# A change to a kernel

A Trainium2 kernel in raw Bass. Each change is traced through the code before it is run; then its result is given, and at the end why.

## The inputs

From the reference program:

~~~python
kernel_name = 'mk_seq_postln_d1_jaxref_r4_234f24'
~~~

The reference program's inputs, by name, type and shape:

~~~text
L0_attn_x: float32 [8, 512, 256]
L0_attn_Wq: float32 [256, 256]
L0_attn_Wk: float32 [256, 256]
L0_attn_Wv: float32 [256, 512]
L0_attn_Wg: float32 [256, 512]
L0_attn_Wo: float32 [512, 256]
L0_attn_gn_weight: float32 [128]
L0_ffn_w_gate: int32 [768, 256]
L0_ffn_w_up: int32 [768, 256]
L0_ffn_w_down: int32 [256, 768]
~~~

## The kernel

This version passes the check below. Parts that the changes do not touch are left out, as marked.

~~~python
from contextlib import ExitStack
import numpy as np
import concourse.bass as bass
from concourse import mybir
F32 = mybir.dt.float32
F32R = mybir.dt.float32r
I32 = mybir.dt.int32
ALU = mybir.AluOpType
ACT = mybir.ActivationFunctionType
P = 128
D = 256
KD = D // P
H = 4
DK = 64
DV = 128
V = H * DV
HID = 768
HB = HID // P
SEQ = 512
TS = SEQ // P
EPS = 1e-5
ROPE_BASE = 10000.0
SCALE = float(np.float32(1.0 / 127.0))
X1T_LAG, DOWN_LAG = 3, 6
FFN_LAG = 4
def rope_tables():
    f32 = np.float32
    inv_freq = (f32(1.0) / np.power(f32(ROPE_BASE), np.arange(0, DK, 2, dtype=f32) / f32(DK))).astype(f32)
    angle = np.outer(np.arange(SEQ, dtype=f32), inv_freq).astype(f32)
    cos, sin = np.cos(angle).astype(np.float64), np.sin(angle).astype(np.float64)
    gamma = 1.0 - np.exp2(-5.0 - np.arange(H))
    steps = np.arange(SEQ) - SEQ // 2
    decay = np.stack([gamma ** steps[:, None] * DK ** -0.5, gamma ** -steps[:, None]], 1)
    wave = np.stack([np.stack([cos, cos], 1), np.stack([-sin, sin], 1)], 1)
    full = decay[:, None, :, :, None, None] * wave[:, :, None, None]
    full = full.reshape(TS, P, 2, 2 * H * DK).transpose(1, 0, 2, 3)
    return np.ascontiguousarray(full.astype(f32))
def build_block(nc, xT, x, w_proj, w_o, gn, w_ffn, rope, out):
    tokens = x.shape[0]
    NT = tokens // P
    NSEQ = NT // TS
    LAST = NT + DOWN_LAG + 1
    FIRST_LOOP = 2
    with ExitStack() as ctx:
        def sb(name, shape, dt=F32):
            return ctx.enter_context(nc.sbuf_tensor(name, shape, dt))
        def bank(name):
            return ctx.enter_context(nc.psum_tensor(name, [P, 512], F32))
        def sem(name):
            return ctx.enter_context(nc.semaphore(name))
# ... lines 51 to 56 left out
        NF = KD * 2 * HID + HB * D
        wf_int = sb("wf_int", [P, NF], I32)
        wp_raw = wf_int[:, 0:3 * KD * 512].bitcast(F32).rearrange("p (c k n) -> p c k n", c=3, k=KD)
        wf_hi = sb("wf_hi", [P, NF], F32R)
        wf_lo = sb("wf_lo", [P, NF], F32R)
# ... lines 62 to 70 left out
        def ffn_part(c):
            return slice(c * NF // 3, (c + 1) * NF // 3)
        def gate_up(w, k, kind, hb):
            at = (k * 2 + kind) * HID + hb * P
            return w[:, at:at + P]
        def down_w(w, hb):
            at = KD * 2 * HID + hb * D
            return w[:, at:at + D]
        xT_raw = sb("xT_raw", [P, 2, KD, 2 * P])
        xT_hi = sb("xT_hi", [P, 2, KD, 2 * P], F32R)
        xT_lo = sb("xT_lo", [P, 2, KD, 2 * P], F32R)
        x_sb = sb("x_sb", [P, 4, D])
        rot_c = sb("rot_c", [P, 512])
        rot_s = sb("rot_s", [P, 512])
        qk = sb("qk", [P, 2, 512])
        kT = sb("kT", [P, 2, 2, P])
        qT = sb("qT", [P, 2, 2, 2, P])
        v_sb = sb("v_sb", [P, 2, V])
        g_sb = sb("g_sb", [P, 2, V])
        attn = sb("attn", [P, 2, H, P])
        state = sb("state", [P, 2, DV])
        sq = sb("sq", [P, P])
        ms = sb("ms", [P, 2, H])
        ms_eps = sb("ms_eps", [P, 2, H])
        rms = sb("rms", [P, 2, H])
        y = sb("y", [P, V])
        yT_hi = sb("yT_hi", [P, V], F32R)
        yT_lo = sb("yT_lo", [P, V], F32R)
        z1 = sb("z1", [P, D])
        st1 = sb("st1", [P, 6])
        mv1 = sb("mv1", [P, 2])
        ve1 = sb("ve1", [P, 1])
        rs1 = sb("rs1", [P, 1])
        x1 = sb("x1", [P, 4, D])
        x1_late = sb("x1_late", [P, 4, D])
        x1T_hi = sb("x1T_hi", [P, 2, KD, 2 * P], F32R)
        x1T_lo = sb("x1T_lo", [P, 2, KD, 2 * P], F32R)
        act_g = sb("act_g", [P, 2, 2 * P])
        h_full = sb("h_full", [P, 2, 2 * P])
        h_hi = sb("h_hi", [P, 2, HB, 2 * P], F32R)
        h_lo = sb("h_lo", [P, 2, HB, 2 * P], F32R)
        z2 = sb("z2", [P, D])
        st2 = sb("st2", [P, 6])
        mv2 = sb("mv2", [P, 2])
        ve2 = sb("ve2", [P, 1])
        rs2 = sb("rs2", [P, 1])
        x2 = sb("x2", [P, 2, D])
        b_rows = [bank("b_rows0"), bank("b_rows1")]
        b_turn = bank("b_turn")
        b_score = bank("b_score")
        b_o = bank("b_o")
        b_state = bank("b_state")
        b_ffn = [bank("b_ffn0"), bank("b_ffn1")]
        wp_in = [sem(f"wp_in{c}") for c in range(3 * KD)]
        wo_in, gn_in = sem("wo_in"), sem("gn_in")
        wf_in = [sem(f"wf_in{c}") for c in range(3)]
        rope_in = [sem(f"rope_in{t}") for t in range(TS)]
        xT_in = [sem(f"xT_in{r}") for r in range(2)]
        x_in = [sem(f"x_in{r}") for r in range(2)]
        consts = sem("consts")
        wp_high, wp_split = sem("wp_high"), sem("wp_split")
        wo_scaled, wo_high, wo_split = sem("wo_scaled"), sem("wo_high"), sem("wo_split")
        filled, wf_high, wf_split = sem("filled"), sem("wf_high"), sem("wf_split")
        wide_counted, wide_summed, wide_known = sem("wide_counted"), sem("wide_summed"), sem("wide_known")
        xT_high, xT_split = sem("xT_high"), sem("xT_split")
        qk_done, v_done, g_done = sem("qk_done"), sem("v_done"), sem("g_done")
        rot_parts, rotated = sem("rot_parts"), sem("rotated")
        qkT_done, qkT_copied = sem("qkT_done"), sem("qkT_copied")
        v_copied, g_gated = sem("v_copied"), sem("g_gated")
        scores_done, masked = sem("scores_done"), sem("masked")
        o_done, state_done, state_copied = sem("o_done"), sem("state_done"), sem("state_copied")
        squared, ms_ready, rms_ready, y_ready = sem("squared"), sem("ms_ready"), sem("rms_ready"), sem("y_ready")
        yT_done, yT_high, yT_split = sem("yT_done"), sem("yT_high"), sem("yT_split")
        wo_done, z1_ready, z1_stats, z1_moments = sem("wo_done"), sem("z1_ready"), sem("z1_stats"), sem("z1_moments")
        z1_var, z1_rstd, x1_ready = sem("z1_var"), sem("z1_rstd"), sem("x1_ready")
        x1T_done, x1T_high, x1T_split = sem("x1T_done"), sem("x1T_high"), sem("x1T_split")
        x1_kept = sem("x1_kept")
        ffn_done = [sem(f"ffn_done{j}") for j in range(3)]
        silu_done = [sem(f"silu_done{j}") for j in range(3)]
        h_ready = [sem(f"h_ready{j}") for j in range(3)]
# ... lines 151 to 155 left out
        def exists(n, lo=0):
            return not isinstance(n, int) or lo <= n < NT
        def is_slot(s, n):
            return isinstance(s, int) and s == n
        def ffn_slot(s):
            return not isinstance(s, int) or FFN_LAG <= s < NT + FFN_LAG
        def states_to(q, t):
            return 3 * q + min(t + 1, TS - 1)
        def row_bank(t, k):
            return b_rows[(5 * t + k) % 2]
        def walk(eng, slot):
            for s in range(FIRST_LOOP * TS):
                slot(s, s // TS, s % TS)
            with eng.Fori(FIRST_LOOP, NSEQ) as q:
                for t in range(TS):
                    slot(TS * q + t, q, t)
            for s in range(NT, LAST):
                slot(s, s // TS, s % TS)
        def walk_to_last(eng, slot):
            for s in range(FIRST_LOOP * TS):
                slot(s, s // TS, s % TS, s + 2 < NT)
            with eng.Fori(FIRST_LOOP, NSEQ - 1) as q:
                for t in range(TS):
                    slot(TS * q + t, q, t, True)
            for s in range(TS * (NSEQ - 1), LAST):
                slot(s, s // TS, s % TS, s + 2 < NT)
        def back(q, t, lag):
            d = t - lag
            return q + d // TS, d % TS
        block = ctx.enter_context(nc.Block())
        @block.sync
        def _(sp):
            def load_xT(pair, ring):
                sp.dma_start(xT_raw[:, ring], xT[:, :, bass.ds(pair * 2 * P, 2 * P)]).then_inc(xT_in[ring], 16)
            def load_x(pair, ring):
                rows = x[bass.ds(pair * 2 * P, 2 * P), :].rearrange("(a p) d -> p a d", p=P)
                sp.dma_start(x_sb[:, 2 * ring:2 * ring + 2, :], rows).then_inc(x_in[ring], 16)
            def load_w_proj(c):
                for k in range(KD):
                    sp.dma_start(wp_raw[:, c, k], w_proj[:, c, k]).then_inc(wp_in[KD * c + k], 16)
# ... lines 196 to 206 left out
            for c in range(3):
                if c == 1:
                    sp.dma_start(rope_sb[:, 2], rope[:, 2]).then_inc(rope_in[2], 16)
                sp.dma_start(wf_int[:, ffn_part(c)], w_ffn[:, ffn_part(c)]).then_inc(wf_in[c], 16)
            sp.dma_start(rope_sb[:, 3], rope[:, 3]).then_inc(rope_in[3], 16)
            load_x(1, 1)
            def slot(s, q, t):
# ... lines 214 to 225 left out
                if exists(n):
                    tn = back(q, t, DOWN_LAG + 1)[1]
                    sp.wait_ge(x2_ready, n + 1)
                    sp.dma_start(out[bass.ds(n * P, P), :], x2[:, tn % 2, :]).then_inc(stored[tn % 2], 16)
            for s in range(0, FIRST_LOOP * TS):
                slot(s, s // TS, s % TS)
# ... lines 232 to 239 left out
        def _(pe):
            def wait_bank(s, k, stages):
                n, banks = len(stages), 2 if len(stages) == len(row_stages) else 1
                for d in range(banks, 6 * n, banks):
                    back_slots, stage = divmod(k - d, n)
                    lag, read = stages[stage]
                    m = s + back_slots - lag
                    if exists(m):
                        pe.wait_ge(read, m + 1)
                        return
            row_stages = [(0, rot_parts), (0, v_copied), (0, g_gated), (2, z1_ready), (DOWN_LAG, z2_ready)]
            turn_stages = [(1, qkT_copied), (X1T_LAG, x1T_split), (2, yT_split)]
            def split_product(dst, stat, mov, begun=False, more=False):
                n = len(stat)
                for i in range(n):
                    (sh, sl), (mh, ml) = stat[i], mov[i]
                    passes = [(sh, mh), (sh, ml), (sl, mh)]
                    passes = [p for p in passes if p[0] is not None and p[1] is not None]
                    for j, (a, b) in enumerate(passes):
                        mm = pe.matmul(dst, a, b, start=(i == 0 and j == 0 and not begun),
                                       stop=(i == n - 1 and j == len(passes) - 1 and not more))
                return mm
            def turn_qk(s, q, t):
                n, tn = s - 1, back(q, t, 1)[1]
                if exists(n):
                    pe.wait_ge(rotated, n + 1)
                    wait_bank(s, 0, turn_stages)
                    for b in range(4):
                        mm = pe.transpose(b_turn[:, b * P:(b + 1) * P], qk[:, tn % 2, b * P:(b + 1) * P], ident[:])
                    mm.then_inc(qkT_done, 1)
            def project(s, q, t, c, done):
                if not exists(s):
                    return
                ring, at = (t // 2) % 2, (t % 2) * P
                stat = [(xT_hi[:, ring, k, at:at + P], xT_lo[:, ring, k, at:at + P]) for k in range(KD)]
                mov = [(wp_hi[:, c, k, :], wp_lo[:, c, k, :]) for k in range(KD)]
                if c == 0:
                    pe.wait_ge(xT_split, s + 1)
                wait_bank(s, c, row_stages)
                if is_slot(s, 0):
                    for k in range(KD):
                        pe.wait_ge(wp_split, KD * c + k + 1)
                        mm = split_product(row_bank(t, c)[:], stat[k:k + 1], mov[k:k + 1], k > 0, k < KD - 1)
                else:
                    mm = split_product(row_bank(t, c)[:], stat, mov)
                mm.then_inc(done, 1)
            def score(s, q, t):
                n, tn = s - 1, back(q, t, 1)[1]
                if exists(n):
                    pe.wait_ge(qkT_copied, n + 1)
                    if exists(n - 1):
                        pe.wait_ge(masked, n)
                    for pr in range(2):
                        mm = pe.matmul(b_score[:, pr * 2 * P:(pr + 1) * 2 * P], kT[:, tn % 2, pr, :],
                                       qT[:, tn % 2, pr].rearrange("p a b -> p (a b)"), start=True, stop=True)
                    mm.then_inc(scores_done, 1)
            def turn_x1(s, q, t):
                n, tn = s - X1T_LAG, back(q, t, X1T_LAG)[1]
                if exists(n):
                    pe.wait_ge(x1_ready, n + 1)
                    wait_bank(s, 1, turn_stages)
                    for k in range(KD):
                        mm = pe.transpose(b_turn[:, k * P:(k + 1) * P], x1[:, tn, k * P:(k + 1) * P], ident[:])
                    mm.then_inc(x1T_done, 1)
            def retain(s, q, t):
                n, (qn, tn) = s - 1, back(q, t, 1)
                if not exists(n):
                    return
                pe.wait_ge(masked, n + 1)
                pe.wait_ge(v_copied, n + 1)
                if exists(n - 1):
                    pe.wait_ge(y_ready, n)
                if tn > 0:
                    pe.wait_ge(state_copied, states_to(qn, tn - 1))
                for h in range(H):
                    dst = b_o[:, h * DV:(h + 1) * DV]
                    if tn > 0:
                        pe.matmul(dst, qT[:, tn % 2, h // 2, h % 2, :], state[:, h // 2, :], start=True, stop=False)
                    mm = pe.matmul(dst, attn[:, tn % 2, h, :], v_sb[:, tn % 2, h * DV:(h + 1) * DV],
                                   start=(tn == 0), stop=True)
                mm.then_inc(o_done, 1)
                if tn < TS - 1:
                    if tn == 0 and exists(n - 2):
                        pe.wait_ge(state_copied, states_to(qn, tn) - 1)
                    for pr in range(2):
                        mm = pe.matmul(b_state[:, pr * 256:(pr + 1) * 256],
                                       qk[:, tn % 2, 256 + pr * P:256 + (pr + 1) * P],
                                       v_sb[:, tn % 2, pr * 256:(pr + 1) * 256],
                                       start=(tn == 0 and pr == 0), stop=(tn == TS - 2),
                                       skip_group_check=True)
                    mm.then_inc(state_done, 1)
            def turn_y(s, q, t):
                n = s - 2
                if exists(n):
                    pe.wait_ge(y_ready, n + 1)
                    wait_bank(s, 2, turn_stages)
                    for h in range(H):
                        mm = pe.transpose(b_turn[:, h * P:(h + 1) * P], y[:, h * P:(h + 1) * P], ident[:])
                    mm.then_inc(yT_done, 1)
            def gate_up_block(s, q, t, j, wide):
                if not ffn_slot(s):
                    return
                f, ring = s - FFN_LAG, ((t - FFN_LAG) // 2) % 2
                hb, dst = 3 * (t % 2) + j, b_ffn[(3 * t + j) % 2]
                if j == 0:
                    pe.wait_ge(x1T_split, s - 2 if t % 2 == 0 else s - 3)
                if j == 2:
                    pe.wait_ge(h_ready[0], f + 1)
                elif exists(f - 1):
                    pe.wait_ge(h_ready[j + 1], f)
                mov = [(x1T_hi[:, ring, k, :], x1T_lo[:, ring, k, :]) for k in range(KD)]
                for kind in range(2):
                    stat = [(gate_up(wf_hi, k, kind, hb), gate_up(wf_lo, k, kind, hb) if wide else None)
                            for k in range(KD)]
                    mm = split_product(dst[:, kind * 256:(kind + 1) * 256], stat, mov)
                mm.then_inc(ffn_done[j], 1)
            def attention_out(s, q, t):
                n = s - 2
                if exists(n):
                    pe.wait_ge(yT_split, n + 1)
                    if is_slot(s, 2):
                        pe.wait_ge(wo_split, 1)
                    wait_bank(s, 3, row_stages)
                    stat = [(yT_hi[:, h * P:(h + 1) * P], yT_lo[:, h * P:(h + 1) * P]) for h in range(H)]
                    mov = [(wo_hi[:, h, :], wo_lo[:, h, :]) for h in range(H)]
                    split_product(row_bank(t, 3)[:, 0:D], stat, mov).then_inc(wo_done, 1)
            def down(s, q, t, wide):
                n = s - DOWN_LAG
                if not exists(n):
                    return
                ring, at = ((t - DOWN_LAG) // 2) % 2, (t % 2) * P
                wait_bank(s, 4, row_stages)
                for j in range(3):
                    pe.wait_ge(h_split[j], s - FFN_LAG if t % 2 == 0 else s - FFN_LAG - 1)
                    stat = [(h_hi[:, ring, hb, at:at + P], h_lo[:, ring, hb, at:at + P]) for hb in (j, 3 + j)]
                    mov = [(down_w(wf_hi, hb), down_w(wf_lo, hb) if wide else None) for hb in (j, 3 + j)]
                    mm = split_product(row_bank(t, 4)[:, 0:D], stat, mov, j > 0, j < 2)
                mm.then_inc(down_done, 1)
            def first_half(s, q, t):
                turn_qk(s, q, t)
                project(s, q, t, 0, qk_done)
                project(s, q, t, 1, v_done)
                score(s, q, t)
                turn_x1(s, q, t)
                project(s, q, t, 2, g_done)
                retain(s, q, t)
            def second_half(s, q, t, wide):
                turn_y(s, q, t)
                gate_up_block(s, q, t, 0, wide)
                gate_up_block(s, q, t, 1, wide)
                attention_out(s, q, t)
                down(s, q, t, wide)
                gate_up_block(s, q, t, 2, wide)
            def slot(s, q, t, wide):
                first_half(s, q, t)
                second_half(s, q, t, wide)
# ... lines 396 to 423 left out
            def rest(wide):
                second_half(FFN_LAG, FFN_LAG // TS, FFN_LAG % TS, wide)
                for s in range(FFN_LAG + 1, FIRST_LOOP * TS):
                    slot(s, s // TS, s % TS, wide)
                with pe.Fori(FIRST_LOOP, NSEQ) as q:
                    for t in range(TS):
                        slot(TS * q + t, q, t, wide)
                drain(wide)
# ... lines 432 to 435 left out
            for c in range(3):
                mm = pe.matmul(b_ffn[0][:, 0:1], ones[:], wide_rows[:, c:c + 1], start=(c == 0), stop=(c == 2))
            mm.then_inc(wide_summed, 1)
            first_half(FFN_LAG, FFN_LAG // TS, FFN_LAG % TS)
            pe.wait_ge(wide_known, 1)
            some_wide = pe.value_load(wide_flag[0:1, 0:1])
            with pe.If(some_wide != 0):
                rest(True)
            with pe.Else():
                rest(False)
        @block.scalar
        def _(act):
            def xT_high_part(s, q, t):
                ring, at = t // 2, (t % 2) * P
                act.wait_ge(xT_in[ring], 16 * (q + 1))
                if exists(s - 4):
                    act.wait_ge(g_done, s - 3)
                act.copy(xT_hi[:, ring, :, at:at + P], xT_raw[:, ring, :, at:at + P]).then_inc(xT_high, 1)
            def gate(s, t, j):
                u, f = (3 * t + j) % 2, s - FFN_LAG
                act.wait_ge(ffn_done[j], f + 1)
                if j == 2:
                    act.wait_ge(h_ready[0], f + 1)
                elif exists(f - 1):
                    act.wait_ge(h_ready[j + 1], f)
                act.activation(act_g[:, u], b_ffn[u][:, 0:256], ACT.Silu, scale=SCALE).then_inc(silu_done[j], 1)
            def high(s, t, j):
                hb, u, f = 3 * (t % 2) + j, (3 * t + j) % 2, s - FFN_LAG
                act.wait_ge(h_ready[j], f + 1)
                if exists(f - 4):
                    act.wait_ge(down_done, f - 2 if t % 2 == 0 else f - 3)
                act.copy(h_hi[:, ((t - FFN_LAG) // 2) % 2, hb], h_full[:, u]).then_inc(h_high[j], 1)
            act.wait_ge(filled, 1)
            act.activation(silu_first[:], half_neg[:, 0:1], ACT.Silu)
            xT_high_part(0, 0, 0)
            xT_high_part(1, 0, 1)
            for c in range(3):
                for k in range(KD):
                    act.wait_ge(wp_in[KD * c + k], 16)
                    act.copy(wp_hi[:, c, k], wp_raw[:, c, k]).then_inc(wp_high, 1)
            def slot(s, q, t, ahead):
                n1, n2, n3 = s - 1, s - 2, s - 3
                q1, t1 = back(q, t, 1)
                if exists(n1):
                    act.wait_ge(qkT_done, n1 + 1)
                    if is_slot(s, 1):
                        act.wait_ge(consts, 1)
                    if exists(n1 - 2):
                        act.wait_ge(o_done, n1 - 1)
                    half = DK
                    src = b_turn[:].rearrange("p (b n) -> p b n", b=4)
                    act.copy(kT[:, t1 % 2], src[:, 2:4, :])
                    for a in range(2):
                        rows = slice(a * half, (a + 1) * half)
                        last = act.copy(qT[rows, t1 % 2, :, a, :], src[rows, 0:2, :])
                    last.then_inc(qkT_copied, 1)
                if ffn_slot(s - 1):
                    high(s - 1, t - 1, 2)
                if ahead:
                    xT_high_part(s + 2, *back(q, t, -2))
                n4 = s - 4
                if exists(n4):
                    t4 = back(q, t, 4)[1]
                    act.wait_ge(x1_ready, n4 + 1)
                    if exists(n4 - 4):
                        act.wait_ge(z2_ready, n4 - 3)
                    act.copy(x1_late[:, t4, :], x1[:, t4, :]).then_inc(x1_kept, 1)
                if exists(s):
                    act.wait_ge(v_done, s + 1)
                    if exists(n2):
                        act.wait_ge(o_done, n2 + 1)
                        q2, t2 = back(q, t, 2)
                        act.wait_ge(state_done, states_to(q2, t2))
                    act.copy(v_sb[:, t % 2], row_bank(t, 1)[:]).then_inc(v_copied, 1)
                if exists(n3):
                    ring, at = ((t - 3) // 2) % 2, ((t - 3) % 2) * P
                    act.wait_ge(x1T_done, n3 + 1)
                    if exists(n3 - 4):
                        act.wait_ge(ffn_done[2], n3 - 2 if (t - 3) % 2 == 0 else n3 - 3)
                    act.copy(x1T_hi[:, ring, :, at:at + P],
                             b_turn[:, 0:KD * P].rearrange("p (k n) -> p k n", k=KD)).then_inc(x1T_high, 1)
                if exists(s):
                    act.wait_ge(g_done, s + 1)
# ... lines 519 to 521 left out
                if exists(n2):
                    act.wait_ge(yT_done, n2 + 1)
                    if exists(n3):
                        act.wait_ge(wo_done, n3 + 1)
                    act.copy(yT_hi[:], b_turn[:]).then_inc(yT_high, 1)
                if exists(n1):
                    act.wait_ge(o_done, n1 + 1)
                    if exists(n1 - 2):
                        act.wait_ge(ms_ready, n1 - 1)
                    for h in range(H):
                        if h > 0 or exists(n1 - 1):
                            act.wait_ge(squared, 4 * n1 + h)
                        act.activation(sq[:], b_o[:, h * DV:(h + 1) * DV], ACT.Square, scale=float(DV) ** -0.5,
                                       accum_out=ms[:, t1 % 2, h:h + 1]).then_inc(squared, 1)
                if exists(n1) and t1 < TS - 1:
                    act.wait_ge(state_done, states_to(q1, t1))
                    for a in range(2):
                        rows = slice(a * DK, (a + 1) * DK)
                        last = act.copy(state[rows], b_state[rows].rearrange("p (c n) -> p c n", c=2)[
                            :, :, a * DV:(a + 1) * DV])
                    last.then_inc(state_copied, 1)
                for c in {1: (0,), 2: (1, 2)}.get(s, ()) if isinstance(s, int) else ():
                    act.wait_ge(wf_in[c], 16)
                    act.copy(wf_hi[:, ffn_part(c)], wf_int[:, ffn_part(c)]).then_inc(wf_high, 1)
                if ffn_slot(s):
                    gate(s, t, 0)
                    gate(s, t, 1)
                    high(s, t, 0)
                    high(s, t, 1)
                    gate(s, t, 2)
            walk_to_last(act, slot)
        @block.vector
        def _(dve):
            for c in range(3):
                for k in range(KD):
                    dve.wait_ge(wp_high, KD * c + k + 1)
                    dve.tensor_tensor(wp_lo[:, c, k], wp_raw[:, c, k], wp_hi[:, c, k].bitcast(F32),
                                      ALU.subtract).then_inc(wp_split, 1)
            def prepare_wo():
                dve.wait_ge(wo_in, 16)
                dve.wait_ge(gn_in, 16)
                dve.tensor_scalar(wo_raw[:], wo_raw[:], gn_sb[:, 0:1], None, ALU.mult).then_inc(wo_scaled, 1)
                dve.wait_ge(wo_scaled, 1)
                dve.tensor_copy(wo_hi[:], wo_raw[:]).then_inc(wo_high, 1)
                dve.wait_ge(wo_high, 1)
                dve.tensor_tensor(wo_lo[:], wo_raw[:], wo_hi[:].bitcast(F32), ALU.subtract).then_inc(wo_split, 1)
            def split_ffn(c):
                part = ffn_part(c)
                dve.wait_ge(wf_high, c + 1)
                dve.tensor_tensor(wf_lo[:, part], wf_int[:, part], wf_hi[:, part].bitcast(F32),
                                  ALU.subtract).then_inc(wf_split, 1)
                dve.wait_ge(wf_split, c + 1)
                dve.tensor_scalar(wf_int[:, part].bitcast(F32), wf_lo[:, part].bitcast(F32), 0.0, None,
                                  ALU.not_equal, ALU.add, accum_out=wide_rows[:, c:c + 1]).then_inc(wide_counted, 1)
            def slot(s, q, t):
                n1, n2, n3, n6 = s - 1, s - 2, s - 3, s - DOWN_LAG
                q1, t1 = back(q, t, 1)
                if is_slot(s, 1):
                    prepare_wo()
                if is_slot(s, 4):
                    dve.wait_ge(wide_summed, 1)
                    dve.tensor_copy(wide_flag[:], b_ffn[0][:, 0:1]).then_inc(wide_known, 1)
                if exists(s):
                    dve.wait_ge(qk_done, s + 1)
                    if isinstance(s, int) and s < TS:
                        dve.wait_ge(rope_in[s], 16)
                    if exists(n1):
                        dve.wait_ge(rotated, n1 + 1)
                    src = row_bank(t, 0)[:]
                    halves = lambda ap: ap.rearrange("p (c e f) -> p c e f", e=2, f=DK // 2)
                    dve.tensor_tensor(rot_c[:], src, rope_sb[:, t, 0, :], ALU.mult)
                    for e in range(2):
                        last = dve.tensor_tensor(halves(rot_s[:])[:, :, e], halves(src)[:, :, 1 - e],
                                                 halves(rope_sb[:, t, 1, :])[:, :, e], ALU.mult)
                    last.then_inc(rot_parts, 1)
                if exists(n3):
                    t3 = back(q, t, 3)[1]
                    dve.wait_ge(z1_rstd, n3 + 1)
                    if exists(n3 - 4):
                        dve.wait_ge(x1_kept, n3 - 3)
                        dve.wait_ge(x1T_done, n3 - 3)
                    dve.tensor_scalar(x1[:, t3, :], z1[:], mv1[:, 0:1], rs1[:, 0:1], ALU.subtract,
                                      ALU.mult).then_inc(x1_ready, 1)
                n7 = s - DOWN_LAG - 1
                if exists(n7):
                    q7, t7 = back(q, t, DOWN_LAG + 1)
                    dve.wait_ge(z2_rstd, n7 + 1)
                    if exists(n7 - 2):
                        dve.wait_ge(stored[t7 % 2], 16 * (2 * q7 + t7 // 2))
                    dve.tensor_scalar(x2[:, t7 % 2, :], z2[:], mv2[:, 0:1], rs2[:, 0:1], ALU.subtract,
                                      ALU.mult).then_inc(x2_ready, 1)
                if exists(s):
                    dve.wait_ge(rot_parts, s + 1)
                    if exists(n2):
                        q2, t2 = back(q, t, 2)
                        dve.wait_ge(qkT_done, n2 + 1)
                        dve.wait_ge(state_done, states_to(q2, t2))
                    dve.tensor_tensor(qk[:, t % 2], rot_c[:], rot_s[:], ALU.add).then_inc(rotated, 1)
                if exists(n1):
                    dve.wait_ge(scores_done, n1 + 1)
                    if is_slot(s, 1):
                        dve.wait_ge(consts, 1)
                    if exists(n1 - 2):
                        dve.wait_ge(o_done, n1 - 1)
                    dve.tensor_tensor(attn[:, t1 % 2].rearrange("p a b -> p (a b)"), b_score[:],
                                      causal[:].rearrange("p a b -> p (a b)"), ALU.mult).then_inc(masked, 1)
                if is_slot(s, 2) or is_slot(s, 3):
                    split_ffn(s - 2)
                if exists(n3):
                    ring, at = ((t - 3) // 2) % 2, ((t - 3) % 2) * P
                    dve.wait_ge(x1T_high, n3 + 1)
                    dve.tensor_tensor(x1T_lo[:, ring, :, at:at + P],
                                      b_turn[:, 0:KD * P].rearrange("p (k n) -> p k n", k=KD),
                                      x1T_hi[:, ring, :, at:at + P].bitcast(F32), ALU.subtract).then_inc(x1T_split, 1)
                if exists(n2):
                    dve.wait_ge(yT_high, n2 + 1)
                    dve.tensor_tensor(yT_lo[:], b_turn[:], yT_hi[:].bitcast(F32), ALU.subtract).then_inc(yT_split, 1)
                def hidden(j):
                    u, f = (3 * t + j) % 2, s - FFN_LAG
                    dve.wait_ge(silu_done[j], f + 1)
                    if j == 2:
                        dve.wait_ge(h_split[0], f + 1)
                    elif exists(f - 1):
                        dve.wait_ge(h_split[j + 1], f)
                    dve.tensor_tensor(h_full[:, u], b_ffn[u][:, 256:512], act_g[:, u], ALU.mult).then_inc(h_ready[j], 1)
                if ffn_slot(s):
                    hidden(0)
                    hidden(1)
                if is_slot(s, 3):
                    split_ffn(2)
                if exists(n1):
                    dve.wait_ge(rms_ready, n1 + 1)
                    dve.wait_ge(g_gated, n1 + 1)
                    if exists(n1 - 1):
                        dve.wait_ge(yT_done, n1)
                    for h in range(H):
                        cols = slice(h * DV, (h + 1) * DV)
                        last = dve.scalar_tensor_tensor(y[:, cols], b_o[:, cols], rms[:, t1 % 2, h:h + 1],
                                                        g_sb[:, t1 % 2, cols], ALU.mult, ALU.mult)
                    last.then_inc(y_ready, 1)
                if exists(n2):
                    q2, t2 = back(q, t, 2)
                    dve.wait_ge(wo_done, n2 + 1)
                    dve.wait_ge(x_in[t2 // 2], 16 * (q2 + 1))
                    if exists(n3):
                        dve.wait_ge(x1_ready, n3 + 1)
                    dve.tensor_tensor(z1[:], row_bank(t, 3)[:, 0:D], x_sb[:, t2, :], ALU.add).then_inc(z1_ready, 1)
                    dve.wait_ge(z1_ready, n2 + 1)
                    dve.bn_stats(st1[:], z1[:]).then_inc(z1_stats, 1)
                if exists(n6):
# ... lines 672 to 676 left out
                    if exists(n2):
                        dve.wait_ge(z1_stats, n2 + 1)
                    dve.scalar_tensor_tensor(z2[:], row_bank(t, 4)[:, 0:D], SCALE * SCALE, x1_late[:, t6, :],
                                             ALU.mult, ALU.add).then_inc(z2_ready, 1)
                if exists(n2):
                    if not exists(n6):
                        dve.wait_ge(z1_stats, n2 + 1)
                    dve.bn_aggr(mv1[:], st1[:]).then_inc(z1_moments, 1)
# ... lines 685 to 691 left out
                if exists(n6):
                    if not ffn_slot(s):
                        dve.wait_ge(z2_stats, n6 + 1)
                    dve.bn_aggr(mv2[:], st2[:]).then_inc(z2_moments, 1)
            walk(dve, slot)
        @block.gpsimd
        def _(pool):
            pool.memset(ident[:], 0.0)
            pool.memset(ones[:], 1.0)
            pool.memset(causal[:], 1.0)
            pool.memset(qT[:], 0.0)
            pool.memset(eps[:], EPS)
            pool.memset(half_neg[:], -0.5).then_inc(filled, 1)
            pool.wait_ge(filled, 1)
            pool.affine_select(out=ident[:], in_=ident[:], compare_op=ALU.not_equal, fill=1.0, base=0,
                               pattern=[[-1, P]], channel_multiplier=1)
            pool.affine_select(out=causal[:], in_=causal[:], compare_op=ALU.is_ge, fill=0.0, base=0,
                               pattern=[[0, H], [1, P]], channel_multiplier=-1).then_inc(consts, 1)
            def split_xT(s, q, t):
                ring, at = t // 2, (t % 2) * P
                pool.wait_ge(xT_high, s + 1)
                pool.tensor_tensor(xT_lo[:, ring, :, at:at + P], xT_raw[:, ring, :, at:at + P],
                                   xT_hi[:, ring, :, at:at + P].bitcast(F32), ALU.subtract).then_inc(xT_split, 1)
            def low(s, t, j):
                u, hb = (3 * t + j) % 2, 3 * (t % 2) + j
                ring = ((t - FFN_LAG) // 2) % 2
                pool.wait_ge(h_high[j], s - FFN_LAG + 1)
                pool.tensor_tensor(h_lo[:, ring, hb], h_full[:, u], h_hi[:, ring, hb].bitcast(F32),
                                   ALU.subtract).then_inc(h_split[j], 1)
            split_xT(0, 0, 0)
            split_xT(1, 0, 1)
            def slot(s, q, t, ahead):
                n1, n2, n6 = s - 1, s - 2, s - DOWN_LAG
                q1, t1 = back(q, t, 1)
                if ffn_slot(s - 1):
                    low(s - 1, t - 1, 2)
                if ahead:
                    split_xT(s + 2, *back(q, t, -2))
                if exists(n1):
                    pool.wait_ge(squared, 4 * n1 + 4)
                    if exists(n1 - 2):
                        pool.wait_ge(y_ready, n1 - 1)
                    pool.tensor_tensor(ms_eps[:, t1 % 2], ms[:, t1 % 2], eps[:], ALU.add).then_inc(ms_ready, 1)
                    pool.wait_ge(ms_ready, n1 + 1)
                    pool.tensor_tensor(rms[:, t1 % 2], ms_eps[:, t1 % 2], half_neg[:], ALU.pow).then_inc(rms_ready, 1)
                def inv_std(n, moments, var, rstd, mv, ve, rs):
                    pool.wait_ge(moments, n + 1)
                    pool.tensor_tensor(ve[:], mv[:, 1:2], eps[:, 0:1], ALU.add).then_inc(var, 1)
                    pool.wait_ge(var, n + 1)
                    pool.tensor_tensor(rs[:], ve[:], half_neg[:, 0:1], ALU.pow).then_inc(rstd, 1)
                if ffn_slot(s):
                    low(s, t, 0)
# ... lines 744 to 749 left out
def kernel(L0_attn_x, L0_attn_Wq, L0_attn_Wk, L0_attn_Wv, L0_attn_Wg, L0_attn_Wo, L0_attn_gn_weight,
# ... lines 751 to 753 left out
    def laid(a):
        return np.ascontiguousarray(np.asarray(a))
    x = laid(L0_attn_x).reshape(-1, D)
    rows = lambda w: w.reshape(-1, P, w.shape[1]).transpose(1, 0, 2)
# ... lines 758 to 770 left out
    args = [nc.dram_tensor(n, a.shape, mybir.dt.from_np(a.dtype), kind="ExternalInput").ap()
            for n, a in arrays.items()]
    out = nc.dram_tensor("out_0", x.shape, F32, kind="ExternalOutput").ap()
# ... lines 774 to 777 left out
~~~

## The check

Each version is built for the chip and then run in the instruction-level simulator with its race detector on. The run must end, and the outputs must be finite and agree with the reference within bounds. A version can fail by a data race, a semaphore race, a deadlock, NaN or inf, wrong values, a read of memory that it has not written, or a refusal by the build. The simulator fills memory that was never written with NaN and refuses most reads of bytes that still belong to an earlier tile.

## Change 1, to the kernel above

~~~diff
--- before.py
+++ after.py
@@ -83,12 +83,15 @@
         rot_c = sb("rot_c", [P, 512])
         rot_s = sb("rot_s", [P, 512])
         qk = sb("qk", [P, 2, 512])
-        kT = sb("kT", [P, 2, 2, P])
-        qT = sb("qT", [P, 2, 2, 2, P])
+        qkT_hi = sb("qkT_hi", [P, 4, P], F32R)
+        qkT_lo = sb("qkT_lo", [P, 4, P], F32R)
+        qdiag_hi = sb("qdiag_hi", [P, 2, 2, P], F32R)
+        qdiag_lo = sb("qdiag_lo", [P, 2, 2, P], F32R)
         v_sb = sb("v_sb", [P, 2, V])
         g_sb = sb("g_sb", [P, 2, V])
-        attn = sb("attn", [P, 2, H, P])
-        state = sb("state", [P, 2, DV])
+        attn = sb("attn", [P, H, P])
+        state_hi = sb("state_hi", [P, 2, 2, DV], F32R)
+        state_lo = sb("state_lo", [P, 2, 2, DV], F32R)
         sq = sb("sq", [P, P])
         ms = sb("ms", [P, 2, H])
         ms_eps = sb("ms_eps", [P, 2, H])
@@ -102,19 +105,18 @@
         ve1 = sb("ve1", [P, 1])
         rs1 = sb("rs1", [P, 1])
         x1 = sb("x1", [P, 4, D])
-        x1_late = sb("x1_late", [P, 4, D])
         x1T_hi = sb("x1T_hi", [P, 2, KD, 2 * P], F32R)
         x1T_lo = sb("x1T_lo", [P, 2, KD, 2 * P], F32R)
-        act_g = sb("act_g", [P, 2, 2 * P])
-        h_full = sb("h_full", [P, 2, 2 * P])
         h_hi = sb("h_hi", [P, 2, HB, 2 * P], F32R)
         h_lo = sb("h_lo", [P, 2, HB, 2 * P], F32R)
         z2 = sb("z2", [P, D])
+        act_g, h_full, x2, x1_late = (
+            wf_int[:, c * 512:(c + n) * 512].bitcast(F32).rearrange("p (r n) -> p r n", r=rings)
+            for c, n, rings in ((0, 1, 2), (1, 1, 2), (2, 1, 2), (3, 2, 4)))
         st2 = sb("st2", [P, 6])
         mv2 = sb("mv2", [P, 2])
         ve2 = sb("ve2", [P, 1])
         rs2 = sb("rs2", [P, 1])
-        x2 = sb("x2", [P, 2, D])
         b_rows = [bank("b_rows0"), bank("b_rows1")]
         b_turn = bank("b_turn")
         b_score = bank("b_score")
@@ -135,10 +137,12 @@
         xT_high, xT_split = sem("xT_high"), sem("xT_split")
         qk_done, v_done, g_done = sem("qk_done"), sem("v_done"), sem("g_done")
         rot_parts, rotated = sem("rot_parts"), sem("rotated")
-        qkT_done, qkT_copied = sem("qkT_done"), sem("qkT_copied")
+        qkT_done, qkT_high, qkT_split = sem("qkT_done"), sem("qkT_high"), sem("qkT_split")
+        qdiag_high, qdiag_low = sem("qdiag_high"), sem("qdiag_low")
         v_copied, g_gated = sem("v_copied"), sem("g_gated")
         scores_done, masked = sem("scores_done"), sem("masked")
-        o_done, state_done, state_copied = sem("o_done"), sem("state_done"), sem("state_copied")
+        o_done, state_done = sem("o_done"), sem("state_done")
+        state_high, state_split = sem("state_high"), sem("state_split")
         squared, ms_ready, rms_ready, y_ready = sem("squared"), sem("ms_ready"), sem("rms_ready"), sem("y_ready")
         yT_done, yT_high, yT_split = sem("yT_done"), sem("yT_high"), sem("yT_split")
         wo_done, z1_ready, z1_stats, z1_moments = sem("wo_done"), sem("z1_ready"), sem("z1_stats"), sem("z1_moments")
@@ -248,7 +252,7 @@
                         pe.wait_ge(read, m + 1)
                         return
             row_stages = [(0, rot_parts), (0, v_copied), (0, g_gated), (2, z1_ready), (DOWN_LAG, z2_ready)]
-            turn_stages = [(1, qkT_copied), (X1T_LAG, x1T_split), (2, yT_split)]
+            turn_stages = [(1, qkT_split), (X1T_LAG, x1T_split), (2, yT_split)]
             def split_product(dst, stat, mov, begun=False, more=False):
                 n = len(stat)
                 for i in range(n):
@@ -257,7 +261,8 @@
                     passes = [p for p in passes if p[0] is not None and p[1] is not None]
                     for j, (a, b) in enumerate(passes):
                         mm = pe.matmul(dst, a, b, start=(i == 0 and j == 0 and not begun),
-                                       stop=(i == n - 1 and j == len(passes) - 1 and not more))
+                                       stop=(i == n - 1 and j == len(passes) - 1 and not more),
+                                   skip_group_check=begun or more)
                 return mm
             def turn_qk(s, q, t):
                 n, tn = s - 1, back(q, t, 1)[1]
@@ -286,12 +291,14 @@
             def score(s, q, t):
                 n, tn = s - 1, back(q, t, 1)[1]
                 if exists(n):
-                    pe.wait_ge(qkT_copied, n + 1)
+                    pe.wait_ge(qdiag_high, n + 1)
+                    pe.wait_ge(qdiag_low, n + 1)
                     if exists(n - 1):
                         pe.wait_ge(masked, n)
                     for pr in range(2):
-                        mm = pe.matmul(b_score[:, pr * 2 * P:(pr + 1) * 2 * P], kT[:, tn % 2, pr, :],
-                                       qT[:, tn % 2, pr].rearrange("p a b -> p (a b)"), start=True, stop=True)
+                        diag = [w[:, pr].rearrange("p a b -> p (a b)") for w in (qdiag_hi, qdiag_lo)]
+                        mm = split_product(b_score[:, pr * 2 * P:(pr + 1) * 2 * P],
+                                           [(qkT_hi[:, 2 + pr], qkT_lo[:, 2 + pr])], [diag])
                     mm.then_inc(scores_done, 1)
             def turn_x1(s, q, t):
                 n, tn = s - X1T_LAG, back(q, t, X1T_LAG)[1]
@@ -310,17 +317,20 @@
                 if exists(n - 1):
                     pe.wait_ge(y_ready, n)
                 if tn > 0:
-                    pe.wait_ge(state_copied, states_to(qn, tn - 1))
-                for h in range(H):
-                    dst = b_o[:, h * DV:(h + 1) * DV]
+                    pe.wait_ge(state_split, states_to(qn, tn - 1))
+                for pr in range(2):
                     if tn > 0:
-                        pe.matmul(dst, qT[:, tn % 2, h // 2, h % 2, :], state[:, h // 2, :], start=True, stop=False)
-                    mm = pe.matmul(dst, attn[:, tn % 2, h, :], v_sb[:, tn % 2, h * DV:(h + 1) * DV],
-                                   start=(tn == 0), stop=True)
+                        mov = [w[:, pr].rearrange("p a b -> p (a b)") for w in (state_hi, state_lo)]
+                        split_product(b_o[:, pr * 2 * DV:(pr + 1) * 2 * DV], [(qkT_hi[:, pr], qkT_lo[:, pr])],
+                                      [mov], begun=pr > 0, more=True)
+                    for h in (2 * pr, 2 * pr + 1):
+                        mm = pe.matmul(b_o[:, h * DV:(h + 1) * DV], attn[:, h, :],
+                                       v_sb[:, tn % 2, h * DV:(h + 1) * DV],
+                                       start=(tn == 0 and h == 0), stop=(h == H - 1), skip_group_check=True)
                 mm.then_inc(o_done, 1)
                 if tn < TS - 1:
                     if tn == 0 and exists(n - 2):
-                        pe.wait_ge(state_copied, states_to(qn, tn) - 1)
+                        pe.wait_ge(state_split, states_to(qn, tn) - 1)
                     for pr in range(2):
                         mm = pe.matmul(b_state[:, pr * 256:(pr + 1) * 256],
                                        qk[:, tn % 2, 256 + pr * P:256 + (pr + 1) * P],
@@ -467,6 +477,9 @@
                 act.copy(h_hi[:, ((t - FFN_LAG) // 2) % 2, hb], h_full[:, u]).then_inc(h_high[j], 1)
             act.wait_ge(filled, 1)
             act.activation(silu_first[:], half_neg[:, 0:1], ACT.Silu)
+            zero = attn[:].rearrange("p (c a) n -> p c a n", c=2)
+            for diag in (qdiag_hi, qdiag_lo, state_hi, state_lo):
+                act.copy(diag[:], zero)
             xT_high_part(0, 0, 0)
             xT_high_part(1, 0, 1)
             for c in range(3):
@@ -480,15 +493,15 @@
                     act.wait_ge(qkT_done, n1 + 1)
                     if is_slot(s, 1):
                         act.wait_ge(consts, 1)
-                    if exists(n1 - 2):
-                        act.wait_ge(o_done, n1 - 1)
-                    half = DK
+                    if exists(n1 - 1):
+                        act.wait_ge(o_done, n1)
                     src = b_turn[:].rearrange("p (b n) -> p b n", b=4)
-                    act.copy(kT[:, t1 % 2], src[:, 2:4, :])
+                    act.copy(qkT_hi[:], src).then_inc(qkT_high, 1)
+                    act.wait_ge(qkT_high, n1 + 1)
                     for a in range(2):
-                        rows = slice(a * half, (a + 1) * half)
-                        last = act.copy(qT[rows, t1 % 2, :, a, :], src[rows, 0:2, :])
-                    last.then_inc(qkT_copied, 1)
+                        rows = slice(a * DK, (a + 1) * DK)
+                        last = act.copy(qdiag_hi[rows, :, a, :], qkT_hi[rows, 0:2, :].bitcast(F32))
+                    last.then_inc(qdiag_high, 1)
                 if ffn_slot(s - 1):
                     high(s - 1, t - 1, 2)
                 if ahead:
@@ -537,9 +550,9 @@
                     act.wait_ge(state_done, states_to(q1, t1))
                     for a in range(2):
                         rows = slice(a * DK, (a + 1) * DK)
-                        last = act.copy(state[rows], b_state[rows].rearrange("p (c n) -> p c n", c=2)[
-                            :, :, a * DV:(a + 1) * DV])
-                    last.then_inc(state_copied, 1)
+                        last = act.copy(state_hi[rows, :, a, :], b_state[rows].rearrange(
+                            "p (c n) -> p c n", c=2)[:, :, a * DV:(a + 1) * DV])
+                    last.then_inc(state_high, 1)
                 for c in {1: (0,), 2: (1, 2)}.get(s, ()) if isinstance(s, int) else ():
                     act.wait_ge(wf_in[c], 16)
                     act.copy(wf_hi[:, ffn_part(c)], wf_int[:, ffn_part(c)]).then_inc(wf_high, 1)
@@ -581,6 +594,15 @@
                 if is_slot(s, 4):
                     dve.wait_ge(wide_summed, 1)
                     dve.tensor_copy(wide_flag[:], b_ffn[0][:, 0:1]).then_inc(wide_known, 1)
+                if exists(n1):
+                    src = b_turn[:].rearrange("p (b n) -> p b n", b=4)
+                    dve.wait_ge(qkT_high, n1 + 1)
+                    dve.tensor_tensor(qkT_lo[:], src, qkT_hi[:].bitcast(F32), ALU.subtract).then_inc(qkT_split, 1)
+                    dve.wait_ge(qkT_split, n1 + 1)
+                    for a in range(2):
+                        rows = slice(a * DK, (a + 1) * DK)
+                        last = dve.tensor_copy(qdiag_lo[rows, :, a, :], qkT_lo[rows, 0:2, :].bitcast(F32))
+                    last.then_inc(qdiag_low, 1)
                 if exists(s):
                     dve.wait_ge(qk_done, s + 1)
                     if isinstance(s, int) and s < TS:
@@ -621,9 +643,9 @@
                     dve.wait_ge(scores_done, n1 + 1)
                     if is_slot(s, 1):
                         dve.wait_ge(consts, 1)
-                    if exists(n1 - 2):
-                        dve.wait_ge(o_done, n1 - 1)
-                    dve.tensor_tensor(attn[:, t1 % 2].rearrange("p a b -> p (a b)"), b_score[:],
+                    if exists(n1 - 1):
+                        dve.wait_ge(o_done, n1)
+                    dve.tensor_tensor(attn[:].rearrange("p a b -> p (a b)"), b_score[:],
                                       causal[:].rearrange("p a b -> p (a b)"), ALU.mult).then_inc(masked, 1)
                 if is_slot(s, 2) or is_slot(s, 3):
                     split_ffn(s - 2)
@@ -659,6 +681,14 @@
                         last = dve.scalar_tensor_tensor(y[:, cols], b_o[:, cols], rms[:, t1 % 2, h:h + 1],
                                                         g_sb[:, t1 % 2, cols], ALU.mult, ALU.mult)
                     last.then_inc(y_ready, 1)
+                if exists(n1) and t1 < TS - 1:
+                    dve.wait_ge(state_high, states_to(q1, t1))
+                    for a in range(2):
+                        rows = slice(a * DK, (a + 1) * DK)
+                        last = dve.tensor_tensor(state_lo[rows, :, a, :], b_state[rows].rearrange(
+                            "p (c n) -> p c n", c=2)[:, :, a * DV:(a + 1) * DV],
+                            state_hi[rows, :, a, :].bitcast(F32), ALU.subtract)
+                    last.then_inc(state_split, 1)
                 if exists(n2):
                     q2, t2 = back(q, t, 2)
                     dve.wait_ge(wo_done, n2 + 1)
@@ -699,7 +729,7 @@
             pool.memset(ident[:], 0.0)
             pool.memset(ones[:], 1.0)
             pool.memset(causal[:], 1.0)
-            pool.memset(qT[:], 0.0)
+            pool.memset(attn[:], 0.0)
             pool.memset(eps[:], EPS)
             pool.memset(half_neg[:], -0.5).then_inc(filled, 1)
             pool.wait_ge(filled, 1)
~~~

### Trace

1. Hunks in order.
 - Buffers: `kT`, `qT` and `state` go; `qkT_hi/lo`, `qdiag_hi/lo` and `state_hi/lo` come, all F32R and single. `attn` loses its ring of two.
 - `act_g`, `h_full`, `x2`, `x1_late` become views of `wf_int`.
 - Semaphores: `qkT_copied` and `state_copied` go; `qkT_high`, `qkT_split`, `qdiag_high`, `qdiag_low`, `state_high`, `state_split` come.
 - PE: `turn_stages`, `split_product` (`skip_group_check`), `score` and `retain` (banks `b_score`, `b_o`).
 - ACT: zero copies, `qkT_hi`, `qdiag_hi`, `state_hi`.
 - DVE: `qkT_lo`, `qdiag_lo`, `attn`, `state_lo`.
 - Pool: memset of `attn` in place of `qT`.

2. Space. Removed per partition: 2 (`kT`) + 4 (`qT`) + 2 (half of `attn`) + 1 (`state`) + 4 + 2 + 2 + 2 = 19 KiB. Added: six buffers of 2 KiB = 12 KiB. SBUF use falls. Semaphores grow by four, and the printed ones number around a hundred against the 256 on the core, of which some are reserved.

3. View bounds. NF = 2*2*768 + 6*256 = 4608, so `ffn_part` gives 0:1536, 1536:3072, 3072:4608. `act_g` is 0:512, `h_full` 512:1024, `x2` 1024:1536 and `x1_late` 1536:2560. With rings 2, 2, 2, 4 every inner size is 256. The views are disjoint; the first three lie in part 0, `x1_late` in part 1.

4. Can a view be written while `split_ffn` still uses `wf_int`? The late user is `tensor_scalar(wf_int[:, part]...)`: part 0 at DVE slot 2, part 1 at slot 3. `act_g` is first written in `gate(4,...)`, after `ffn_done[0]`, which PE raises only after `wide_known`; DVE issues that at slot 4, behind all three splits on its FIFO. `h_full` and `x2` come later still. Part 0 closes.

5. `x1_late` is tighter. ACT slot 4 waits `x1_ready` >= 1, and DVE raises that in slot 3 before `split_ffn(1)`. That wait alone does not protect columns 1536:2560. What else has ACT waited on? At the head of slot 4 it waits `qkT_done` >= 4. PE's `turn_qk` there calls `wait_bank(4, 0, turn_stages)`: d=1, divmod(-1,3) = (-1,2), stage `(2, yT_split)`, m = 4-1-2 = 1, so it waits `yT_split` >= 2. DVE makes that second increment in slot 3, after `split_ffn(1)` in a strict FIFO. The chain covers the write. ACT's own reads of part 1 happened in slot 2.

6. Initial zeros. Pool clears `attn` ahead of the `half_neg` memset that raises `filled`; ACT waits `filled`, then copies [P,2,2,128] into all four block-diagonal buffers, which have that shape. Pool does not synchronise its cores between instructions, but each core runs its instructions in order and completion joins all eight, so the later `filled` covers the earlier memset. DVE first overwrites `attn` after `scores_done`, which follows `qdiag_high`, which follows the zero copies on ACT. Its writes to `qdiag_lo` and `state_lo` follow `qkT_high` and `state_high` likewise. Off-diagonal halves are never written again.

7. Single `qkT` and `qdiag`. ACT at slot s has n1 = s-1 and waits `o_done` >= n1, the retain of token tile n1-1. At s=1 nothing precedes; at s=2 it needs 1; in the Fori every trip has the wait; at s=NT it needs NT-1. On PE that retain follows the score of the same tile, so every PE read of the old contents is done. The old DVE reads preceded `qdiag_low`, which that score awaited. DVE's new `qkT_lo` and `qdiag_lo` writes sit behind `qkT_high`, inheriting the wait. Same-engine reads are guarded by `act.wait_ge(qkT_high, n1 + 1)` and `dve.wait_ge(qkT_split, n1 + 1)`.

8. Bank `b_turn`: ACT reads it, then DVE after `qkT_high`; ACT's `qdiag_hi` source is SBUF, so it does not collide with DVE. `turn_x1` gets stage 0 from `wait_bank` and waits `qkT_split` >= s, which is raised after both reads. No collision.

9. Could the DVE wait at the slot head form a cycle? It needs ACT's slot head and PE's `turn_qk`, which need `rotated` and `yT_split` from DVE slot s-1. ACT slot s-1 ends in `gate` calls fed by PE and DVE of slot s-1. The new `o_done` wait repeats what ACT already met for `squared` in slot s-1. Score then needs `qdiag_low`, produced before DVE asks for `qk_done` of slot s. In slot 4, `wide_summed` is raised before PE's `first_half(4)`. No back edge appears in the printed lines.

10. `attn` single: DVE waits `o_done` >= n1 before rewriting, so retain n1-1 has read it. That value was already needed for `y` in the previous slot. PE reads after `masked`.

11. State. ACT writes `state_hi` after `state_done`, raised by matmuls behind retain's state reads. DVE writes `state_lo` after `state_high` and raises `state_split`. Each sequence gives three increments; tn=1 in sequence 0 waits 1, tn=3 waits 3, tn=0 in sequence 1 waits states_to(1,0)-1 = 3. PE rewrites `b_state` only after that, so the DVE read is finished. DVE's halves start at partitions 0 and 64 in all operands, with one PSUM input, shapes [64,2,128].

12. Written bits in `b_o`. At tn=0 only h=0 starts: it clears the bank's bits, and h=1..3 overwrite their clear columns. At tn>0 the first pass for pr=0 starts and clears all; later passes and heads 0, 1 add. For pr=1, `begun=True` means no start; columns 256:512 have clear bits, so the first pass overwrites and the rest add. M is 128, so all quadrants agree. The Trainium skill's PSUM page states this one-start idiom for disjoint columns. `b_score` starts twice, but the pr=0 group is complete before the second start.

13. Values. `qkT[:, 2+pr]` against the diagonal `qdiag[:, pr]` yields [keys, head, query], the order `causal` expects. `qkT[:, pr]` against the diagonal state yields [query, a, dv], landing on heads 2pr and 2pr+1. Hi and lo products drop only lo*lo. The changed matmul pairs are F32R with F32R or F32 with F32, with at most 256 moving columns.

14. Left out are, among other lines, drain, the PE start, the z2 waits and the kernel tail; unchanged lines there cannot name a removed buffer without appearing in the diff.

15. No fault was found. The riskiest new access is ACT's `x1_late` write into part 1 of `wf_int`; `turn_stages`' `(2, yT_split)`, through `qkT_done`, closes it. The forecast is a pass, with residual doubt in the omitted lines and the builder.

Verdict before the run: it passes the check (chance of passing: 87 in 100).

### Result

The version passed the check.

## Why change 1 passed

A near version failed with a data race:

~~~text
PsumBankConflict: PSUM bank conflict (core 0): DVE READ(b_turn) and the earlier Activation READ(b_turn) both use PSUM bank 2, partitions 0-31, and nothing orders them: the earlier instruction is Activation instruction #18 and engine DVE is only synchronized with Activation instructions through #17.
Prior Instruction I-3125 : ACT TensorCopy out=[dt.float32r@qdiag_hi_set:[[512, 64], [256, 2], [1, 128]]] in=[dt.float32@b_turn_set:[[512, 64], [1, 256]]] 
Current Instruction I-4067 : DVE TensorTensor wait:S[qkT_high]>=1 out=[dt.float32r@qkT_lo_set:[[512, 128], [1, 512]]] in=[dt.float32@b_turn_set:[[512, 128], [1, 512]], dt.float32@qkT_hi_set:[[512, 128], [1, 512]]] op=AluOpType.subtract 
~~~

From that version to this one (the hunks that bear on the fault; 4 others are left out):

~~~diff
--- before.py
+++ after.py
@@ -495,7 +498,8 @@
                     src = b_turn[:].rearrange("p (b n) -> p b n", b=4)
                     act.copy(qkT_hi[:], src).then_inc(qkT_high, 1)
+                    act.wait_ge(qkT_high, n1 + 1)
                     for a in range(2):
                         rows = slice(a * DK, (a + 1) * DK)
-                        last = act.copy(qdiag_hi[rows, :, a, :], src[rows, 0:2, :])
+                        last = act.copy(qdiag_hi[rows, :, a, :], qkT_hi[rows, 0:2, :].bitcast(F32))
                     last.then_inc(qdiag_high, 1)
                 if ffn_slot(s - 1):
@@ -594,11 +598,10 @@
                     src = b_turn[:].rearrange("p (b n) -> p b n", b=4)
                     dve.wait_ge(qkT_high, n1 + 1)
-                    dve.tensor_tensor(qkT_lo[:], src, qkT_hi[:].bitcast(F32), ALU.subtract)
-                    dve.wait_ge(qdiag_high, n1 + 1)
+                    dve.tensor_tensor(qkT_lo[:], src, qkT_hi[:].bitcast(F32), ALU.subtract).then_inc(qkT_split, 1)
+                    dve.wait_ge(qkT_split, n1 + 1)
                     for a in range(2):
                         rows = slice(a * DK, (a + 1) * DK)
-                        last = dve.tensor_tensor(qdiag_lo[rows, :, a, :], src[rows, 0:2, :],
-                                                 qdiag_hi[rows, :, a, :].bitcast(F32), ALU.subtract)
-                    last.then_inc(qkT_split, 1)
+                        last = dve.tensor_copy(qdiag_lo[rows, :, a, :], qkT_lo[rows, 0:2, :].bitcast(F32))
+                    last.then_inc(qdiag_low, 1)
                 if exists(s):
                     dve.wait_ge(qk_done, s + 1)
~~~

The easiest place to break is `b_turn`: ACT makes `qkT_hi` from it, then DVE reads it again for `qkT_lo` as soon as `qkT_high` arrives. After that increment ACT must stay off the bank until it is ordered after DVE's read. It does, because the block-diagonal copy takes `qkT_hi[rows, 0:2, :].bitcast(F32)`, in SBUF, behind `act.wait_ge(qkT_high, n1 + 1)`.

The near version copied `src[rows, 0:2, :]`, so ACT read `b_turn` after raising `qkT_high`. The message names that pair: I-3125, writing `qdiag_hi`, is Activation instruction #18, while I-4067, waiting `qkT_high` >= 1, is ordered only through #17. Its `qdiag_high` wait came after I-4067 and could not help. Two reads conflict here: the message counts them, and the Trainium skill's PSUM page agrees that ScalarE and VectorE reads of one bank and quadrant at once raise `PSUM_COLLISION`.

In this version DVE also builds `qdiag_lo` from `qkT_lo`. So the q and k transposes in `b_turn` get one ACT read and one DVE read per token tile, in that order, and `qkT_split`, raised by the second, releases the bank to `turn_x1`. Behaviour on a chip: not run.

The trace in hindsight. The forecast was right. Step 8 decided it: "ACT's `qdiag_hi` source is SBUF, so it does not collide with DVE" is what the near version lacked, and its wait `qkT_split` >= s recounts.

Step 14 is false: "cannot name a removed buffer without appearing in the diff". An unchanged line is exactly what the hunks need not show; that no left-out line uses a removed name was a guess, which the pass settles.

Step 2's "around a hundred" printed semaphores recounts to 78 after the change.

Step 5's chain recounts: divmod(-1, 3) = (-1, 2), m = 1, `yT_split` >= 2, raised in DVE slot 3 behind `split_ffn(1)`. The pass also settles step 15's doubt about the builder.

To carry over. When a change makes ACT and DVE both read one PSUM bank and quadrant, ACT first, check that the semaphore releasing DVE covers ACT's last read of that bank before DVE's, and that ACT does not read the bank again until it is ordered after DVE's read.
